# A change to a kernel

A Trainium2 kernel in raw Bass. Each change is traced through the code before it is run; then its result is given, and at the end why.

## The inputs

From the reference program:

~~~python
kernel_name = 'mk_sandwich_d1_jaxref_r8_2a0493'
~~~

The reference program's inputs, by name, type and shape:

~~~text
L0_attn_x: float32 [4, 512, 256]
L0_attn_Wq: float32 [2048, 256]
L0_attn_Wkv: float32 [256, 256]
L0_attn_Wkvh: float32 [32, 256]
L0_attn_Wg: float32 [32, 256]
L0_attn_Wout: float32 [256, 2048]
L0_ffn_router: float32 [256, 8]
L0_ffn_w_up_gate: float32 [8, 256, 352]
L0_ffn_w_down: float32 [8, 176, 256]
L0_ffn_shared_w_up_gate: float32 [256, 1408]
L0_ffn_shared_w_down: float32 [704, 256]
~~~

## The kernel

This version passes the check below. Parts that the changes do not touch are left out, as marked.

~~~python
from contextlib import ExitStack
import numpy as np
import concourse.bass as bass
from concourse import mybir
F32 = mybir.dt.float32
F32R = mybir.dt.float32r
BF16 = mybir.dt.bfloat16
U32 = mybir.dt.uint32
ALU = mybir.AluOpType
ACT = mybir.ActivationFunctionType
AX = mybir.AxisListType
P = 128
# ... lines 13 to 23 left out
def decoder_layer(nc, x, wq, w0, wout, cos_t, sin_t, ident, causal, before, iota8,
                  router, w_up, w_dn, sw_up, sw_dn, out, dims):
    B, SEQ, H, D, E, NE, NS, CAP, HID, SHID = dims
    T = B * SEQ
    TILES = T // P
    TPB = SEQ // P
# ... lines 30 to 61 left out
    out_v = out.rearrange("(b t p) e -> b p t e", p=P, t=TPB)
    with ExitStack() as ctx:
        def sem(name):
            return ctx.enter_context(nc.semaphore(name))
# ... lines 66 to 76 left out
        X_AT, XT_HI, XT_LO, Y_AT = 0, 16 * KB, 32 * KB, 48 * KB
# ... lines 78 to 89 left out
        x_sb = place("x_sb", X_AT, [TILES, E])
# ... lines 91 to 93 left out
        y_sb = place("y_sb", Y_AT, [TILES, E])
# ... lines 95 to 109 left out
        vp = place("vp", R2 + 32 * KB, [TILES, D])
# ... lines 111 to 131 left out
        xn2_after = place("xn2", R1, [TILES, E])
# ... lines 133 to 185 left out
        out_shift = place("out_shift", ROPE, [TILES])
# ... lines 187 to 190 left out
        stats = small("stats", [TILES, 6])
        mv = small("mv", [TILES, 2])
        eps_sb = small("eps_sb", [1])
        std, rstd, shift, var_eps = (small(n, [TILES]) for n in ("std", "rstd", "shift", "var_eps"))
        neg_half = small("neg_half", [TPB])
        neg_mean = small("neg_mean", [TILES])
        neg_max, row_sum = (small(n, [2, NT]) for n in ("neg_max", "row_sum"))
        row_inv, inv_t = (small(n, [2, NT, SQ]) for n in ("row_inv", "inv_t"))
        rt_raw = small("rt_raw", [EO, 32])
        rt_hi, rt_lo = (small(n, [EO, 32], F32R) for n in ("rt_hi", "rt_lo"))
        before_b, ones_b = (small(n, [P], BF16) for n in ("before_b", "ones_b"))
        iota_sb = small("iota_sb", [NE])
        chosen, counts = ([small(f"{n}{g}", [NE, TPB], BF16) for g in range(B)] for n in ("chosen", "counts"))
        same_expert = small("same_expert", [NE, TPB], BF16)
        gap, egap, den = (small(n, [TILES]) for n in ("gap", "egap", "den"))
        cw, pos, keep = (small(n, [2, TILES]) for n in ("cw", "pos", "keep"))
        at_in, at_out = (small(n, [2, TILES], U32) for n in ("at_in", "at_out"))
        id_in, rope_in, consts_in, w0_in = sem("id_in"), sem("rope_in"), sem("consts_in"), sem("w0_in")
        wq_in, wo_in = ([sem(f"{n}{c}") for c in range(WC)] for n in ("wq_in", "wo_in"))
        x_in = [sem(f"x_in{b}") for b in range(B)]
        x_in_rest = sem("x_in_rest")
        kh_row_in = [sem(f"kh_row_in{r}") for r in range(2)]
        kvh_stored = sem("kvh_stored")
        dve_c = sem("dve_c")
        w0_hi_ready, w0_split, rt_hi_ready, consts_made = (
            sem("w0_hi_ready"), sem("w0_split"), sem("rt_hi_ready"), sem("consts_made"))
        var_ready, std_ready, xn_ready = sem("var_ready"), sem("std_ready"), sem("xn_ready")
        rstd_ready, xshift_ready = sem("rstd_ready"), sem("xshift_ready")
        xt_psum, xt_hi_ready, xt_lo_ready = sem("xt_psum"), sem("xt_hi_ready"), sem("xt_lo_ready")
        k_psum, k_cos_ready, k_sin_ready, kt_ready = (
            sem("k_psum"), sem("k_cos_ready"), sem("k_sin_ready"), sem("kt_ready"))
        gate_psum, gate_copied, v_psum = sem("gate_psum"), sem("gate_copied"), sem("v_psum")
        v_ready = sem("v_ready")
        f_ready, hc_ready, vcol_psum, vcol_ready = sem("f_ready"), sem("hc_ready"), sem("vcol_psum"), sem("vcol_ready")
        wq_hi_ready, wq_ready, wo_hi_ready, wo_ready = (
            sem("wq_hi_ready"), sem("wq_ready"), sem("wo_hi_ready"), sem("wo_ready"))
        q_psum, q_cos_ready, q_sin_ready, q_sum_ready, q_hi_ready, q_ready = (
            sem("q_psum"), sem("q_cos_ready"), sem("q_sin_ready"), sem("q_sum_ready"),
            sem("q_hi_ready"), sem("q_ready"))
        kh_scaled, kh_hi_ready, kh_ready, k_lo_ready = (
            sem("kh_scaled"), sem("kh_hi_ready"), sem("kh_ready"), sem("k_lo_ready"))
        s_psum, max_ready, exp_ready, inv_ready = sem("s_psum"), sem("max_ready"), sem("exp_ready"), sem("inv_ready")
        inv_stored, inv_row_in = ([sem(f"{n}{r}") for r in range(2)] for n in ("inv_stored", "inv_row_in"))
        pt_psum, pt_first_ready, pt_second_ready, pt_rest_ready = (
            sem("pt_psum"), sem("pt_first_ready"), sem("pt_second_ready"), sem("pt_rest_ready"))
        o_psum, o_ready, o_hi_ready, o_lo_ready = sem("o_psum"), sem("o_ready"), sem("o_hi_ready"), sem("o_lo_ready")
        proj_psum, y_taken = sem("proj_psum"), sem("y_taken")
        y_n_ready, x2_ready = sem("y_n_ready"), sem("x2_ready")
        var2_ready, rstd2_ready, std2_ready, shift_ready = (
            sem("var2_ready"), sem("rstd2_ready"), sem("std2_ready"), sem("shift_ready"))
        xn2_ready, out_normed = sem("xn2_ready"), sem("out_normed")
        zeros_made, slots_cleared = sem("zeros_made"), sem("slots_cleared")
        sw_in, sdn_in, sw_split_hi, sw_split = sem("sw_in"), sem("sdn_in"), sem("sw_split_hi"), sem("sw_split")
        s_psum_g, s_silu, s_hid_ready, sy_psum, sy_taken = (
            sem("s_psum_g"), sem("s_silu"), sem("s_hid_ready"), sem("sy_psum"), sem("sy_taken"))
        logit_psum, logit_copied, token_psum = (
            sem("logit_psum"), sem("logit_copied"), sem("token_psum"))
        gap_ready, egap_ready, rows_known = sem("gap_ready"), sem("egap_ready"), sem("rows_known")
        chosen_ready, pos_psum, pos_taken, slots_ready = (
            sem("chosen_ready"), sem("pos_psum"), sem("pos_taken"), sem("slots_ready"))
        scattered = [sem("scattered0"), sem("scattered1"), sem("scattered_after")]
        token_taken = sem("token_taken")
        xg_in, up_in, dn_in = ([sem(f"{n}{r}") for r in range(2)] for n in ("xg_in", "up_in", "dn_in"))
        up_hi_ready, up_ready = sem("up_hi_ready"), sem("up_ready")
        xg_psum, xg_hi_ready, xg_ready = sem("xg_psum"), sem("xg_hi_ready"), sem("xg_ready")
        gu_psum, silu_ready, gu_free = sem("gu_psum"), sem("silu_ready"), sem("gu_free")
        shared_padded = sem("shared_padded")
        pad_ready, hid_hi_ready, hid_ready = sem("pad_ready"), sem("hid_hi_ready"), sem("hid_ready")
        dn_hi_ready, dn_ready = sem("dn_hi_ready"), sem("dn_ready")
# ... lines 260 to 266 stand in the diff
        def head(i):
            return i % H
        def batch(i):
            return i // H
        def back_step(b):
            return H * (b + 1) + 1
        WQ_FIRST = 2 * WCH
        WO_FIRST = 2
        def wq_part(h):
            return h // WCH if h < WQ_FIRST else h - WQ_FIRST + 2
        def wq_head(i):
            return i + WQ_FIRST if i + WQ_FIRST < H else None
        def wo_head(i):
            return i + WO_FIRST if i + WO_FIRST < H else None
        def y_tile(b, t):
            at = b * SEQ + t % 2 * E
            return y_back[:, t // 2, at:at + E]
        XG_BANKS = [(0, 0), (1, 1), (2, None)]
        XG_W = 4 * P
        def xg_src(bank):
            return ps[2][:, 0:EO * P].rearrange("p (o n) -> p o n", o=EO) if bank == 2 else ps[bank][:]
        def xg_dst(buf, o):
            return buf[:, :, XG_W:CAP] if o is None else buf[:, o, 0:XG_W]
        YO_BANKS = [(0, 2), (2, 2), (4, 1)]
        TURN_BANKS = [(4, 5), (6, 3), (7, 4), (6, 7)]
        GATE_BANK, KEY_BANK, VALUE_BANK = [2, 4, 5, 6], [1, 5, 6, 7], [7, 6, 7, 6]
        FACTOR_STEP = 7
        def turn_bank(b, o):
            return (1 if b < B - 1 else 0) + o
        ROUTED = 2
        SPARE = S_BANKS.index([1])
        SPARE_AT = 2 * P
        TURN_LOGITS, POSITIONS = 6, 9
        SCATTER_AT = [11, 13, 14, 15, 16, 17, 18, 19]
        def route_step(b):
            return back_step(b) + 13
        def routes(i):
            return [(b, i - route_step(b)) for b in range(ROUTED)]
        def quarter(n):
            return n % 2, n // 2 * 2
        def quarters(b, n):
            return B * EO + 4 * b + n
        def halves(b, n):
            return quarters(ROUTED, 0) + (b - ROUTED) * EO + n
        def scatters_of(b, i):
            at = [route_step(b) + n for n in SCATTER_AT]
            return [m for m in range(2 * TPB) if at[m] == i or (i == UNITS and at[m] >= UNITS)]
        LOGIT_BANK = [None, None, 4, 6]
        TOKEN_AT = [(3, SPARE_AT), (3, SPARE_AT), (6, 0), (7, 0)]
        POS_AT = 384
        def logit_parts(g):
            return 2 * (g + 1) if g < ROUTED else ROUTED + g + 1
        def group_tiles(g):
            return slice(g * TPB, (g + 1) * TPB)
        def xn2_tile(t):
            b = t // TPB
            return xn2_first[b][:, t % TPB, :] if b < ROUTED else xn2_after[:, t, :]
        def sw_cols(part, i):
            g, w = 2 * P * i, SHW[part][i]
            return ((g, g + w), (g + w, g + 2 * w)) if SHG[part][i] == 2 else ((g, g + 2 * w),)
        def sh_products(j, i, n):
            part = j // B
            return part * B * sum(SHG[0]) + j % B * sum(SHG[part]) + sum(SHG[part][:i]) + n
        def three_pass(pe, psum, w_hi, w_lo, m_hi, m_lo):
            for o in range(EO):
# ... lines 332 to 337 left out
        def _(sp):
            sp.dma_start(x_sb[:, 0:2, :], x_v[0, :, 0:2, :]).then_inc(x_in[0], 16)
            sp.dma_start(w0_raw[:], w0).then_inc(w0_in, 16)
            sp.dma_start(id_f[:], ident).then_inc(id_in, 16)
            for b in range(1, B):
                sp.dma_start(x_sb[:, b * TPB:(b + 1) * TPB, :], x_v[b]).then_inc(x_in[b], 16)
# ... lines 344 to 360 left out
                elif i >= 2 + PLAIN:
                    sp.wait_ge(k_lo_ready, i - 1 - PLAIN)
                row = batch(i) * 2 * H + head(i)
                sp.dma_start(kh_row[:, i % 2, :], kvh_dram[row:row + 1, :].to_broadcast([P, SEQ])) \
                    .then_inc(kh_row_in[i % 2], 16)
            def spread_inverse(i):
                sp.wait_ge(inv_ready, i + 1)
                sp.dma_start(inv_dram[i].rearrange("(t g c) -> g t c", t=NT, c=SQ),
                             inv_t[0:P:SQ, i % 2, :, :]).then_inc(inv_stored[i % 2], 16)
                sp.wait_ge(inv_stored[i % 2], 16 * (i // 2 + 1))
                if i >= 2:
                    sp.wait_ge(o_ready, i - 1)
                sp.dma_start(inv_row[:, i % 2, :], inv_dram[i:i + 1, :].to_broadcast([P, SEQ])) \
                    .then_inc(inv_row_in[i % 2], 16)
            for i in range(2):
                load_kh_row(i)
            def load_shared(part):
                for n, a, at, p_, a2, at2, w in RUNS:
                    if p_ == part:
                        wide, wide2 = min(P, SHID - a * P), SHW[part][a2]
                        src = sw_up[n][:, :, 2 * P * a:2 * P * a + 2 * wide].rearrange("p o (k w) -> p o k w", k=2)
                        dst = sw_raw[part][:, :, 2 * P * a2:2 * P * a2 + 2 * wide2].rearrange("p o (k w) -> p o k w", k=2)
                        for o in range(EO):
                            sp.dma_start(dst[:, o, :, at2:at2 + w], src[:, o, :, at:at + w]).then_inc(sw_in, 16)
            for i in range(2, 5):
                load_kh_row(i)
                if i == 3:
                    spread_inverse(0)
            spread_inverse(1)
            for i in range(UNITS):
                if i == FACTOR_STEP - 1:
                    sp.wait_ge(hc_ready, 2)
                    sp.dma_start(kvh_dram[2 * H:, :], hc_t[2 * H:, :]).then_inc(kvh_stored, 16)
                if i == FACTOR_STEP:
                    sp.wait_ge(kvh_stored, 32)
                    load_shared(0)
                if i + 5 < UNITS:
                    load_kh_row(i + 5)
                if 4 <= i < 12:
                    if i == 4:
                        sp.wait_ge(zeros_made, 1)
                    n = i - 4
                    sp.dma_start(xg_dram.rearrange("(p s) e -> p s e", p=P)[:, n * 5:(n + 1) * 5, :],
                                 zeros[:].unsqueeze(1).to_broadcast([P, 5, E])).then_inc(slots_cleared, 16)
                if i + 2 < UNITS:
                    spread_inverse(i + 2)
            sp.wait_ge(proj_psum, UNITS)
            for n, a, at, part, a2, at2, w in RUNS:
                sp.dma_start(sdn_sb[at2:at2 + w, part, a2, :], sw_dn[at:at + w, n, a, :]).then_inc(sdn_in, 16)
            sp.sem_inc(yo_stored, 16)
            def load_expert(e, r):
                sp.dma_start(up_raw[:, r, :, :], w_up[bass.ds(e, 1), :, :, :].rearrange("n p o c -> (n p) o c")) \
                    .then_inc(up_in[r], 16)
            def load_down(e, r):
                sp.dma_start(dn_sb[:, r, :, :], w_dn[bass.ds(e, 1), :, :, :].rearrange("n p k c -> (n p) k c")) \
                    .then_inc(dn_in[r], 16)
            def load_slots(e, r):
                sp.dma_start(xg[:, r, :, :], xg_dram[bass.ds(e * CAP, CAP), :].rearrange("(p s) e -> p s e", p=P)) \
                    .then_inc(xg_in[r], 16)
            for e in range(2):
                load_expert(e, e)
                load_down(e, e)
            load_shared(1)
            for b in range(ROUTED):
                sp.wait_ge(scattered[b], 2 * TPB * 16)
# ... lines 426 to 433 stand in the diff
                    e = e0 + r
                    if not last:
                        sp.wait_ge(xg_psum, 3 * e + 3)
                        load_slots(e + 2, r)
                        sp.wait_ge(up_ready, e + 1)
                        load_expert(e + 2, r)
                    sp.wait_ge(yo_ready, 3 * e + 6)
                    sp.dma_start(yg_dram[bass.ds(e * CAP, CAP), :].rearrange("(p s) e -> p s e", p=P), yo) \
                        .then_inc(yo_stored, 16)
                    if not last:
                        load_down(e + 2, r)
# ... lines 445 to 451 stand in the diff
            act.dma_start(x_sb[:, 2:TPB, :], x_v[0, :, 2:TPB, :]).then_inc(x_in_rest, 16)
            act.dma_start(wq_raw[:, 0:WCH, :].rearrange("p h (o d) -> p h o d", o=EO),
                          wq[0:WCH].rearrange("h p o d -> p h o d")).then_inc(wq_in[0], 16)
            act.dma_start(cos_sb, cos_t).then_inc(rope_in, 16)
            act.dma_start(sin_sb[0:64, :], sin_t[64:P, :]).then_inc(rope_in, 16)
            act.dma_start(sin_sb[64:P, :], sin_t[0:64, :]).then_inc(rope_in, 16)
            def std_of_first():
                act.wait_ge(var_ready, 1)
                act.activation(std[:, 0:TPB], mv[:, 0:TPB, 1], ACT.Sqrt, bias=eps_sb[:, 0:1]).then_inc(std_ready, 1)
            def normalize_x(b):
                act.wait_ge(xshift_ready, b)
                if b >= 2:
                    act.wait_ge(xt_psum, (b - 1) * EO)
                for t in range(TPB):
                    g = b * TPB + t
                    act.activation(xn[:, b % 2, t, :], x_sb[:, g, :], ACT.Identity, scale=rstd[:, g:g + 1],
                                   bias=shift[:, g:g + 1]).then_inc(xn_ready, 1)
            def head_of(b):
                for o in range(EO):
                    act.wait_ge(xt_psum, b * EO + o + 1)
                    act.copy(xt_hi[:, o, tok(b)], ps[TURN_BANKS[b][o]][:]).then_inc(xt_hi_ready, 1)
            def gates_of(b):
                act.wait_ge(gate_psum, b + 1)
                rows, src = slice(2 * H * b, 2 * H * (b + 1)), ps[GATE_BANK[b]]
                if b:
                    act.copy(kvh_t[rows, :], src[0:2 * H, :])
                    act.copy(f_t[rows, :], src[2 * H:4 * H, :]).then_inc(gate_copied, 1)
                else:
                    act.activation(f_t[rows, :], src[2 * H:4 * H, :], ACT.Sigmoid).then_inc(gate_copied, 1)
            def sigmoids():
                act.wait_ge(gate_copied, B)
                act.wait_ge(hc_ready, 1)
                act.activation(f_t, f_t, ACT.Sigmoid).then_inc(f_ready, 1)
            def values_of(b):
                act.wait_ge(v_psum, b + 1)
                act.copy(vp[:, b * TPB:(b + 1) * TPB, :], ps[VALUE_BANK[b]][:]).then_inc(v_ready, 1)
            def head_of_wq(h0, h1):
                act.wait_ge(wq_in[h0 // WCH], 16)
                act.copy(wq_hi[:, h0:h1, :, :].rearrange("p h o d -> p (h o d)"),
                         wq_raw[:, h0:h1, :].rearrange("p h n -> p (h n)")).then_inc(wq_hi_ready, 1)
            def head_of_wo(h):
                act.wait_ge(wo_in[h // WCH], 16)
                act.copy(wo_hi[:, h, :], wo_raw[:, h, :]).then_inc(wo_hi_ready, 1)
            def exps(i, groups=range(3)):
                for k in groups:
                    tiles = S_BANKS[k]
                    act.wait_ge(max_ready, 3 * i + (k + 1))
                    if i >= 2:
                        act.wait_ge(pt_psum, 3 * (i - 1))
                    for nt in tiles:
                        bank, at = s_slot(nt)
                        w = P * (nt + 1)
                        ins = act.activation(prob[:, i % 2, ROW_AT[nt]:ROW_AT[nt] + w], ps_s[bank][:, at:at + w], ACT.Exp,
                                             scale=-1.0, bias=neg_max[:, i % 2, nt:nt + 1], accum_out=row_sum[:, i % 2, nt:nt + 1])
                    ins.then_inc(exp_ready, 1)
            def first_turned(i):
                act.wait_ge(pt_psum, 3 * i + 1)
                if i >= 2:
                    act.wait_ge(o_psum, i - 1)
                col = batch(i) * H + head(i)
                act.activation(pt[:, i % 2, COL_AT[0]:COL_AT[0] + SEQ], ps_pt[0][:], ACT.Copy,
                               scale=vcol[:, 0, col:col + 1]).then_inc(pt_first_ready, 1)
            def second_turned(i):
                col = batch(i) * H + head(i)
                act.wait_ge(pt_psum, 3 * i + 2)
# ... lines 517 to 537 left out
            def x_normed(b, tiles=range(TPB)):
# ... lines 539 to 546 left out
                for t in tiles:
                    g = b * TPB + t
                    act.activation(xn2_tile(g), x_sb[:, g, :], ACT.Identity, scale=rstd[:, g:g + 1],
# ... lines 550 to 642 left out
            def first_sum(j):
                for half in range(2):
                    act.wait_ge(sy_psum, 2 * j + half + 1)
                    t = j * TPB + 2 * half
                    act.copy(y_sb[:, t:t + 2, :].rearrange("p t e -> p (t e)"), ps[6 + half][:]).then_inc(sy_taken, 1)
# ... lines 648 to 665 left out
            def expert_steps(e0, last):
                for r in range(2):
# ... lines 668 to 678 left out
                    for k, (t0, n) in enumerate(YO_BANKS):
                        act.wait_ge(yo_psum, 3 * e + (k + 1))
                        act.copy(yo[:, t0:t0 + n, :], ps[6 + k % 2][:, 0:n * E]).then_inc(yo_ready, 1)
# ... lines 682 to 692 left out
            for n, (t0, t1) in enumerate(LAST_LN):
# ... lines 694 to 696 left out
                act.activation(std[:, t0:t1], mv[:, t0:t1, 1], ACT.Sqrt, bias=eps_sb[:, 0:1]).then_inc(std2_ready, 1)
                act.wait_ge(shift_ready, B + n + 1)
                for t in range(t0, t1):
                    act.activation(y_sb[:, t, :], y_sb[:, t, :], ACT.Identity, scale=rstd[:, t:t + 1],
                                   bias=out_shift[:, t:t + 1]).then_inc(out_normed, 1)
        @block.tensor
        def _(pe):
# ... lines 704 to 832 left out
            def turn_quarter(b, n):
                o, t0 = quarter(n)
                pe.wait_ge(xn2_ready, b * TPB + t0 + 2)
                for t in range(t0, t0 + 2):
                    at = SPARE_AT + (t - t0) * P
# ... lines 838 to 1003 left out
            def expert_down(e):
                pe.wait_ge(dn_ready, e + 1)
                for k, (t0, n) in enumerate(YO_BANKS):
# ... lines 1007 to 1009 left out
                    for q in range(n):
                        ts = slice((t0 + q) * P, (t0 + q + 1) * P)
# ... lines 1012 to 1043 left out
        def _(dve):
# ... lines 1045 to 1056 left out
            def stats_of_x(b):
                ts = slice(b * TPB, (b + 1) * TPB)
                dve.wait_ge(x_in[b], 16)
                for t in range(b * TPB, (b + 1) * TPB):
                    if t == 2:
                        dve.wait_ge(x_in_rest, 16)
                    ins = dve.bn_stats(stats[:, t, :], x_sb[:, t, :])
# ... lines 1064 to 1066 left out
                if b:
                    done(ins)
                    dve.tensor_scalar(neg_mean[:, ts], mv[:, ts, 0], -1.0, None, ALU.mult)
                    dve.tensor_scalar(var_eps[:, ts], mv[:, ts, 1], EPS, None, ALU.add).then_inc(var_ready, 1)
                else:
                    ins.then_inc(var_ready, 1)
            def normalize_first():
                dve.wait_ge(std_ready, 1)
                done(dve.reciprocal(rstd[:, 0:TPB], std[:, 0:TPB]))
                for t in range(TPB):
                    dve.tensor_scalar(xn[:, 0, t, :], x_sb[:, t, :], mv[:, t, 0:1], rstd[:, t:t + 1],
# ... lines 1078 to 1102 left out
            def sums_of_gates(k):
# ... lines 1104 to 1107 left out
                dve.tensor_tensor_scan(hc_t[0:n, :], ones_t[0:n, :], kvh_t[0:n, :], 0.0, ALU.mult, ALU.add).then_inc(hc_ready, 1)
# ... lines 1109 to 1115 left out
            def maxima(i, groups=range(3)):
                for k in groups:
                    dve.wait_ge(s_psum, 3 * i + (k + 1))
                    for nt in S_BANKS[k]:
                        bank, at = s_slot(nt)
                        s_ = ps_s[bank][:, at:at + P * (nt + 1)]
                        ins = dve.tensor_tensor_reduce(s_, s_, causal_row[:, (NT - 1 - nt) * P:], 1.0, BIG, ALU.add, ALU.min,
# ... lines 1123 to 1154 left out
            def tile_stats(t0, t1, src):
                for t in range(t0, t1):
                    ins = dve.bn_stats(stats[:, t, :], src(t))
                done(ins)
            def mean_and_var(t0, t1):
                for t in range(t0, t1):
                    ins = dve.bn_aggr(mv[:, t, :], stats[:, t, :])
                return ins
            def variances(b):
                t0, t1 = b * TPB, (b + 1) * TPB
                done(mean_and_var(t0, t1))
                dve.tensor_scalar(var_eps[:, t0:t1], mv[:, t0:t1, 1], EPS, None, ALU.add).then_inc(var2_ready, 1)
# ... lines 1167 to 1174 left out
            def stats_of_x2(b):
                dve.wait_ge(x2_ready, 2 * b + (2 if b < B - 1 else 1))
                tile_stats(b * TPB, (b + 1) * TPB, lambda t: x_sb[:, t, :])
# ... lines 1178 to 1217 left out
            def choose(g):
# ... lines 1219 to 1227 left out
                done(dve.tensor_tensor(chosen[g][:].rearrange("p e t -> p t e"), oh[:, 0, :, :], oh[:, 1, :, :], ALU.add))
                ins = dve.tensor_tensor_scan(counts[g][:].rearrange("p e t -> p (e t)"),
                                             same_expert[:].rearrange("p e t -> p (e t)"),
                                             chosen[g][:].rearrange("p e t -> p (e t)"), 0.0, ALU.mult, ALU.add)
                if g:
                    done(ins)
                    ins = dve.tensor_tensor(counts[g][:], counts[g][:],
                                            counts[g - 1][:, :, TPB - 1:TPB].to_broadcast([P, NE, TPB]), ALU.add)
                ins.then_inc(chosen_ready, 1)
            def find_slots(g):
# ... lines 1238 to 1246 left out
                done(dve.tensor_reduce(pos[:, :, ts], pos_oh[:], AX.X, ALU.add))
                expert_of = top_f[:, :, 0:2].rearrange("p t k -> p k t")
                dve.scalar_tensor_tensor(slot[:], expert_of, float(CAP), pos[:, :, ts], ALU.mult, ALU.add)
                done(dve.tensor_scalar(keep[:, :, ts], pos[:, :, ts], float(CAP), None, ALU.is_lt))
                done(dve.scalar_tensor_tensor(slot_in[:], keep[:, :, ts], -SKIP, slot[:], ALU.mult, ALU.add))
                dve.tensor_scalar(at_in[:, :, ts], slot_in[:], SKIP, None, ALU.add).then_inc(slots_ready, 1)
                done(dve.tensor_scalar(pos[:, :, ts], pos[:, :, ts], float(CAP - 1), None, ALU.min))
                dve.scalar_tensor_tensor(at_out[:, :, ts], expert_of, float(CAP), pos[:, :, ts], ALU.mult, ALU.add) \
# ... lines 1255 to 1345 left out
            def shared_sum(j, halves=range(2)):
                for half in halves:
                    dve.wait_ge(sy_psum, 2 * j + half + 1)
                    t = (j % B) * TPB + 2 * half
                    dst = y_sb[:, t:t + 2, :].rearrange("p t e -> p (t e)")
                    dve.tensor_tensor(dst, ps[6 + half][:], dst, ALU.add).then_inc(sy_taken, 1)
# ... lines 1352 to 1363 left out
            done(dve.tensor_tensor(x_sb[:, (B - 1) * TPB:, :].rearrange("p (o t) e -> p o (t e)", o=EO),
                                   x_sb[:, (B - 1) * TPB:, :].rearrange("p (o t) e -> p o (t e)", o=EO),
                                   y_back[:, :, tok(B - 1)], ALU.add))
            dve.sem_inc(x2_ready, 1)
# ... lines 1368 to 1379 left out
            dve.wait_ge(egap_ready, 1)
            done(dve.tensor_scalar(den[:], egap[:], 1.0, None, ALU.add))
            done(dve.reciprocal(cw[:, 0, :], den[:]))
            done(dve.tensor_tensor(cw[:, 1, :], cw[:, 0, :], egap[:], ALU.mult))
            done(dve.tensor_tensor(cw[:], cw[:], keep[:], ALU.mult))
            def expert_rest(e):
                for k, (bank, o) in enumerate(XG_BANKS):
                    dve.wait_ge(xg_hi_ready, 3 * e + (k + 1))
                    dve.tensor_tensor(xg_dst(xg_lo, o), xg_src(bank), xg_dst(xg_hi, o).bitcast(F32),
                                      ALU.subtract).then_inc(xg_ready, 1)
            def expert_steps(e0, last):
                for r in range(2):
                    e = e0 + r
                    for c in range(2):
                        m = 2 * e + c
                        cs = slice(c * HC, (c + 1) * HC)
                        dve.wait_ge(silu_ready, 2 * m + 1)
                        dve.tensor_tensor(hid2[0:H2, c, :], sg2[0:H2, c, :], ps[5][64:64 + H2, 0:HC],
                                          ALU.mult).then_inc(gu_free, 1)
                        dve.wait_ge(gu_free, 2 * m + 3)
                        dve.tensor_copy(hid2_both[0:H2, cs], hid2[0:H2, c, :]).then_inc(hid_hi_ready, 1)
                        dve.wait_ge(hid_hi_ready, 2 * m + 1)
                        dve.tensor_tensor(hid2_both[LO:LO + H2, cs], hid2[0:H2, c, :],
                                          hid2_both[0:H2, cs].bitcast(F32), ALU.subtract).then_inc(hid_ready, 1)
                        dve.wait_ge(silu_ready, 2 * m + 2)
                        dve.wait_ge(gu_psum, 3 * m + 3)
                        dve.tensor_tensor(hid[:, c, :], sg[:, c, :], ps[4][:, 0:HC], ALU.mult).then_inc(gu_free, 1)
                        dve.wait_ge(gu_free, 2 * m + 4)
                        dve.tensor_copy(hid_hi[:, cs], hid[:, c, :]).then_inc(hid_hi_ready, 1)
                        dve.wait_ge(hid_hi_ready, 2 * m + 2)
                        dve.tensor_tensor(hid_lo[:, cs], hid[:, c, :], hid_hi[:, cs].bitcast(F32),
                                          ALU.subtract).then_inc(hid_ready, 1)
                    if not (last and r == 1):
                        expert_rest(e + 1)
            dve.sem_inc(gu_free, 2)
            dve.memset(sdn_sb[SHW[1][SH - 1]:, 1, SH - 1, :], 0.0).then_inc(shared_padded, 1)
            dve.memset(dn2_lo[0:LO + H2, :].bitcast(F32), 0.0).then_inc(pad_ready, 1)
            dve.memset(hid2_both[32:LO, :].bitcast(F32), 0.0).then_inc(pad_ready, 1)
            dve.wait_ge(pad_ready, 2)
            expert_rest(0)
            with dve.Fori(0, NE // 2 - 1) as pair:
                expert_steps(pair * 2, False)
            expert_steps(NE - 2, True)
            split_shared(1)
            for r in range(2):
                dve.memset(s_hid[SHW[1][SH - 1]:, r, SH - 1, :], 0.0).then_inc(shared_padded, 1)
            def routed_sum(pair, after_shared=False):
                if after_shared:
                    dve.wait_ge(sy_taken, 2 * B + pair + 1)
                for k in range(2):
                    for t in range(2 * pair, 2 * pair + 2):
                        g = 4 * pair + 2 * k + t % 2
                        dve.wait_ge(got_in[g % GR], 16 * (g // GR + 1))
                        if k == 1:
                            dve.wait_ge(got_used, g - 1)
                        dve.scalar_tensor_tensor(y_sb[:, t, :], got[:, g % GR, :], cw[:, k, t:t + 1], y_sb[:, t, :],
                                                 ALU.mult, ALU.add).then_inc(got_used, 1)
                dve.wait_ge(got_used, 4 * (pair + 1))
            def piece_stats(n):
                t0, t1 = LAST_LN[n]
                dve.wait_ge(sy_taken, 2 * B + t1 // 2)
                tile_stats(t0, t1, lambda t: y_sb[:, t, :])
                mean_and_var(t0, t1).then_inc(var2_ready, 1)
            def piece_scale(n):
                ts = slice(*LAST_LN[n])
# ... lines 1445 to 1450 stand in the diff
            shared_hidden(B + 1, [1, 2])
            routed_sum(1)
            shared_sum(B)
            piece_stats(0)
            routed_sum(2)
            shared_hidden(B + 2)
            routed_sum(3)
            piece_scale(0)
            shared_sum(B + 1)
            piece_stats(1)
            routed_sum(4)
            shared_hidden(B + 3)
            routed_sum(5)
            piece_scale(1)
            shared_sum(B + 2)
            piece_stats(2)
            routed_sum(6)
            piece_scale(2)
            shared_sum(2 * B - 1, [0])
            piece_stats(B - 1)
            shared_sum(2 * B - 1, [1])
            piece_scale(B - 1)
# ... lines 1473 to 1478 stand in the diff
            pool.wait_ge(w0_hi_ready, 1)
            pool.wait_ge(xn_ready, TPB)
            pool.tensor_tensor(w0_lo[:], w0_raw[:], w0_hi[:].bitcast(F32), ALU.subtract).then_inc(w0_split, 1)
            def rest_of_wq(h0, h1):
                pool.wait_ge(wq_hi_ready, wq_part(h0) + 1)
                hs = slice(h0, h1)
                pool.tensor_tensor(wq_lo[:, hs, :, :].rearrange("p h o d -> p (h o d)"),
                                   wq_raw[:, hs, :].rearrange("p h n -> p (h n)"),
                                   wq_hi[:, hs, :, :].bitcast(F32).rearrange("p h o d -> p (h o d)"),
                                   ALU.subtract).then_inc(wq_ready, 1)
            def inverse_std(b):
                ts = slice(b * TPB, (b + 1) * TPB)
                pool.wait_ge(var_ready, b + 1)
                pool.tensor_tensor(rstd[:, ts], var_eps[:, ts], neg_half[:], ALU.pow).then_inc(rstd_ready, 1)
                pool.wait_ge(rstd_ready, b)
                pool.tensor_tensor(shift[:, ts], neg_mean[:, ts], rstd[:, ts], ALU.mult).then_inc(xshift_ready, 1)
            def constants():
                pool.wait_ge(consts_in, 4 * 16)
                pool.tensor_scalar(before_b[:], before_f[:], -1.0, None, ALU.add)
                pool.tensor_copy(rt_hi[:], rt_raw[:]).then_inc(rt_hi_ready, 1)
                pool.wait_ge(rt_hi_ready, 1)
                pool.tensor_tensor(rt_lo[:], rt_raw[:], rt_hi[:].bitcast(F32), ALU.subtract)
                pool.memset(causal_row[:, 0:SEQ - P], 0.0)
                pool.tensor_scalar(causal_row[:, SEQ - P:], causal_f[:], -1.0, None, ALU.mult).then_inc(consts_made, 1)
            def roped_keys(b):
                pool.wait_ge(k_sin_ready, b + 1)
                pool.wait_ge(k_cos_ready, b + 1)
                pool.tensor_tensor(kt[:, tok(b)], k_cos[:], k_sw[:], ALU.add).then_inc(kt_ready, 1)
            def rotate(i):
                pool.wait_ge(q_cos_ready, i + 1)
                pool.wait_ge(q_sin_ready, i + 1)
                if i < PLAIN:
                    pool.tensor_tensor(q_rot[:, i, :], q_cos[:], q_sw[:], ALU.add).then_inc(q_ready, 1)
                else:
                    pool.tensor_tensor(q_sw[:], q_cos[:], q_sw[:], ALU.add).then_inc(q_sum_ready, 1)
            def rest_of_queries(i):
                pool.wait_ge(q_hi_ready, i + 1 - PLAIN)
                pool.tensor_tensor(q_lo[:, i % 2, :], q_sw[:], q_hi[:, i % 2, :].bitcast(F32), ALU.subtract) \
                    .then_inc(q_ready, 1)
            def rest_of_keys(i):
                pool.wait_ge(kh_hi_ready, i + 1 - PLAIN)
                pool.tensor_tensor(k_lo[:, i % 2, :], kh_row[:, i % 2, :], k_hi[:, i % 2, :].bitcast(F32), ALU.subtract) \
                    .then_inc(k_lo_ready, 1)
            def scale_keys(i):
                pool.wait_ge(kh_row_in[i % 2], 16 * (i // 2 + 1))
                pool.tensor_tensor(kh_row[:, i % 2, :], kt[:, tok(batch(i))], kh_row[:, i % 2, :], ALU.mult) \
                    .then_inc(kh_scaled, 1)
            def rest_of_output(i):
                pool.wait_ge(o_hi_ready, i + 1)
                pool.tensor_tensor(o_lo[:, i % 2, :], o_t[:], o_hi[:, i % 2, :].bitcast(F32), ALU.subtract) \
                    .then_inc(o_lo_ready, 1)
            def add_y(b, half):
                pool.wait_ge(y_n_ready, TPB * b + 2 * half + 2)
                t0 = b * TPB + 2 * half
                xs = x_sb[:, t0:t0 + 2, :].rearrange("p t e -> p (t e)")
                pool.tensor_tensor(xs, xs, y_back[:, half, tok(b)], ALU.add).then_inc(x2_ready, 1)
            def inverse_std2(b, k):
                pool.wait_ge(var2_ready, 2 * b + k + 1)
                ts = slice(b * TPB, (b + 1) * TPB)
                pool.tensor_tensor(rstd[:, ts], var_eps[:, ts], neg_half[:], ALU.pow).then_inc(rstd2_ready, 1)
            def scatter(b, m):
                t, k = b * TPB + m // 2, m % 2
                pool.indirect_dma_start(
                    xg_dram[:, :], bass.IndirectOffsetOnAxis(ap=at_in[:, k, t:t + 1], axis=0), xn2_tile(t),
                    None, bounds_check=NE * CAP - 1, oob_is_err=False).then_inc(scattered[min(b, ROUTED)], 16)
# ... lines 1544 to 1562 left out
            rest_of_wq(WCH, 2 * WCH)
            roped_keys(2)
            rest_of_queries(2)
            for i in range(UNITS):
                if i:
                    rest_of_output(i - 1)
                if i + 3 < UNITS:
                    scale_keys(i + 3)
                    rotate(i + 3)
                if i == 0:
                    roped_keys(B - 1)
                    pool.wait_ge(kt_ready, B)
                if i + 3 < UNITS:
                    rest_of_keys(i + 3)
                for b in range(B - 1):
                    n = i - back_step(b)
                    if n == 2 or n == 9:
                        inverse_std2(b, n // 9)
                    if n == 5 or n == 7:
                        add_y(b, n // 7)
                for b in range(ROUTED):
                    scatters(b, i)
                if i + 3 < UNITS:
                    rest_of_queries(i + 3)
                if i and wq_head(i - 1) is not None:
                    rest_of_wq(wq_head(i - 1), wq_head(i - 1) + 1)
            rest_of_output(UNITS - 1)
            for b in range(ROUTED):
                scatters(b, UNITS)
            inverse_std2(B - 1, 0)
            for b in range(ROUTED, B):
                pool.wait_ge(slots_ready, b + 1)
                for m in range(2 * TPB):
                    if b == ROUTED and m == TPB:
                        inverse_std2(B - 1, 1)
                    scatter(b, m)
            def split_up(e, r, first):
                hi, lo = up_hl[r]
                pool.wait_ge(up_in[r], 8 * (e - r) + 16)
                if not first:
                    pool.wait_ge(gu_free, 4 * e - 2)
                pool.tensor_copy(hi, up_raw[:, r, :, :]).then_inc(up_hi_ready, 1)
                pool.wait_ge(up_hi_ready, e + 1)
                pool.tensor_tensor(lo, up_raw[:, r, :, :], hi.bitcast(F32), ALU.subtract).then_inc(up_ready, 1)
            def rest_of_down(e, r):
                pool.wait_ge(dn_hi_ready, e + 1)
                pool.tensor_tensor(dn_lo, dn_sb[:, r, 0, :], dn_hi.bitcast(F32), ALU.subtract)
                pool.tensor_tensor(dn2_lo[0:H2, :], dn_sb[0:H2, r, 1, :], dn2_both[0:H2, :].bitcast(F32),
                                   ALU.subtract).then_inc(dn_ready, 1)
            pool.wait_ge(s_psum_g, sh_products(B, 0, 0))
            pool.wait_ge(pad_ready, 1)
            for e in range(NE + 1):
                if e < NE:
                    split_up(e, e % 2, e < 2)
                if e:
                    rest_of_down(e - 1, (e - 1) % 2)
            pool.wait_ge(scattered[ROUTED], 2 * (TILES - ROUTED * TPB) * 16)
            pool.wait_ge(rows_known, B)
            pool.wait_ge(yo_stored, 16 * NE + 16)
            for g in range(2 * TILES):
                k, t = g // 2 % 2, g // 4 * 2 + g % 2
                if g >= GR:
                    pool.wait_ge(got_used, g - GR + 1)
                pool.indirect_dma_start(
# ... lines 1627 to 1638 stand in the diff
    from concourse import mybir as _mybir
    from concourse.bass_utils import run_bass_kernel_spmd as _run
    x, wq, wkv, wkvh, wg, wout, router, w_ug, w_dn, sw_ug, sw_dn = (_np.asarray(inputs[n]) for n in (
        "L0_attn_x", "L0_attn_Wq", "L0_attn_Wkv", "L0_attn_Wkvh", "L0_attn_Wg", "L0_attn_Wout", "L0_ffn_router",
        "L0_ffn_w_up_gate", "L0_ffn_w_down", "L0_ffn_shared_w_up_gate", "L0_ffn_shared_w_down"))
    B, SEQ, E = x.shape
    D = wkv.shape[0] // 2
    H = wq.shape[0] // D
    NE, HID = w_dn.shape[:2]
    J = sw_dn.shape[0]
    NS = 2
    EO = E // 128
    CAP = int(_np.ceil(B * SEQ * 2 / NE * 1.25))
    H2, SHID = HID - 128, J // NS
    def rows(a):
        return a.reshape(EO, 128, -1).transpose(1, 0, 2)
    ug = _np.zeros((NE, E, 2 * 128 + 64 + H2), x.dtype)
    gate, up = w_ug[:, :, :HID], w_ug[:, :, HID:]
    ug[:, :, 0:128], ug[:, :, 128:256] = gate[:, :, :128], up[:, :, :128]
    ug[:, :, 256:256 + H2], ug[:, :, 320:320 + H2] = gate[:, :, 128:], up[:, :, 128:]
    dn = _np.zeros((NE, 128, 2, E), x.dtype)
    dn[:, :, 0], dn[:, :H2, 1] = w_dn[:, :128], w_dn[:, 128:]
    tiles = [(i, min(128, SHID - i)) for i in range(0, SHID, 128)]
    sug = _np.stack([rows(_np.concatenate([sw_ug[:, q + n * SHID + i:q + n * SHID + i + w]
                                           for i, w in tiles for q in (0, J)], axis=1)) for n in range(NS)])
    sdn = _np.zeros((128, NS, len(tiles), E), x.dtype)
    for n in range(NS):
        for a, (i, w) in enumerate(tiles):
            sdn[:w, n, a] = sw_dn[n * SHID + i:n * SHID + i + w]
    pad = _np.zeros((E, 128 - 4 * H), x.dtype)
    w0 = _np.concatenate([wkv.T, wkvh.T, wg.T, pad], axis=1)
    f32 = _np.float32
    inv = (f32(10000.0) ** (-_np.arange(0, D, 2, dtype=f32) / f32(D))).astype(f32)
    ang = _np.arange(SEQ, dtype=f32)[:, None] * inv[None, :]
    cos, sin = _np.cos(ang).T, _np.sin(ang).T
    n = _np.arange(128)
    arrays = {
        "x": x.reshape(B * SEQ, E),
        "wq": wq.reshape(H, D, EO, 128).transpose(0, 3, 2, 1),
        "w0": rows(w0),
        "wout": wout.reshape(E, H, D).transpose(1, 2, 0),
        "cos_t": _np.concatenate([cos, cos]).astype(f32),
        "sin_t": _np.concatenate([-sin, sin]).astype(f32),
        "ident": _np.eye(128, dtype=f32),
        "causal": _np.where(n[None, :] > n[:, None], f32(-1e30), f32(0)).astype(f32),
        "before": (n[:, None] < n[None, :]).astype(f32),
        "iota8": _np.tile(_np.arange(NE, dtype=f32), (128, 1)),
        "router": rows(_np.concatenate([router, _np.zeros((E, 32 - NE), router.dtype)], axis=1)),
        "w_up": ug.reshape(NE, EO, 128, -1).transpose(0, 2, 1, 3),
        "w_dn": dn,
        "sw_up": sug,
        "sw_dn": sdn,
    }
    arrays = {f"in_{k}_dram": _np.ascontiguousarray(a) for k, a in arrays.items()}
    nc = _bacc.Bacc("TRN2", target_bir_lowering=False, num_devices=1)
    args = [nc.dram_tensor(k, a.shape, _mybir.dt.from_np(a.dtype), kind="ExternalInput").ap() for k, a in arrays.items()]
    out = nc.dram_tensor("out_0_dram", (B * SEQ, E), _mybir.dt.from_np(x.dtype), kind="ExternalOutput").ap()
    decoder_layer(nc, *args, out, (B, SEQ, H, D, E, NE, NS, CAP, HID, SHID))
    r = _run(nc, [arrays], core_ids=[0])
    return r.results[0]["out_0_dram"].reshape(B, SEQ, E)
~~~

## The check

Each version is built for the chip and then run in the instruction-level simulator with its race detector on. The run must end, and the outputs must be finite and agree with the reference within bounds. A version can fail by a data race, a semaphore race, a deadlock, NaN or inf, wrong values, a read of memory that it has not written, or a refusal by the build. The simulator fills memory that was never written with NaN and refuses most reads of bytes that still belong to an earlier tile.

## Change 1, to the kernel above

~~~diff
--- before.py
+++ after.py
@@ -260,7 +260,9 @@
         yo_psum, yo_ready, yo_stored = sem("yo_psum"), sem("yo_ready"), sem("yo_stored")
         got_in = [sem(f"got_in{r}") for r in range(GR)]
         got_used = sem("got_used")
+        out_ready = sem("out_ready")
         stored, x2_stored = sem("stored"), sem("x2_stored")
+        ADDED = 2
         LAST_LN = [(b * TPB, (b + 1) * TPB) for b in range(B - 1)] + [(t, t + 2) for t in (TILES - 4, TILES - 2)]
         def tok(b):
             return slice(b * SEQ, (b + 1) * SEQ)
@@ -426,8 +428,7 @@
             sp.wait_ge(scattered[ROUTED], 2 * (TILES - ROUTED * TPB) * 16)
             for e in range(2):
                 load_slots(e, e)
-            sp.wait_ge(x2_ready, 2 * B - 1)
-            for b in range(B):
+            for b in range(ADDED):
                 sp.dma_start(out_v[b], x_sb[:, b * TPB:(b + 1) * TPB, :]).then_inc(x2_stored, 16)
             def expert_steps(e0, last):
                 for r in range(2):
@@ -445,7 +446,11 @@
             with sp.Fori(0, NE // 2 - 1) as pair:
                 expert_steps(pair * 2, False)
             expert_steps(NE - 2, True)
-            sp.wait_ge(x2_stored, 16 * B)
+            for t0, t1 in LAST_LN[ADDED:]:
+                b = t0 // TPB
+                sp.wait_ge(out_ready, t1 - ADDED * TPB)
+                sp.dma_start(out_v[b, :, t0 - b * TPB:t1 - b * TPB, :], y_sb[:, t0:t1, :]).then_inc(stored, 16)
+            sp.wait_ge(x2_stored, 16 * ADDED)
             sp.wait_ge(stored, 16 * len(LAST_LN))
         @block.scalar
         def _(act):
@@ -1445,6 +1450,10 @@
                 dve.wait_ge(std2_ready, n + 1)
                 done(dve.reciprocal(rstd[:, ts], std[:, ts]))
                 shift_of(ts, out_shift)
+            def add_x(t0, t1):
+                for t in range(t0, t1):
+                    dve.wait_ge(out_normed, t + 1)
+                    dve.tensor_tensor(y_sb[:, t, :], x_sb[:, t, :], y_sb[:, t, :], ALU.add).then_inc(out_ready, 1)
             shared_hidden(B)
             shared_hidden(B + 1, [0])
             routed_sum(0)
@@ -1473,6 +1482,7 @@
             routed_sum(7, True)
             piece_stats(B)
             piece_scale(B)
+            add_x((B - 2) * TPB, TILES)
         @block.gpsimd
         def _(pool):
             pool.memset(zeros[:], 0.0).then_inc(zeros_made, 1)
@@ -1627,12 +1637,10 @@
                     got[:, g % GR, :], None, yg_dram[:, :],
                     bass.IndirectOffsetOnAxis(ap=at_out[:, k, t:t + 1], axis=0),
                     bounds_check=NE * CAP - 1, oob_is_err=False).then_inc(got_in[g % GR], 16)
-            pool.wait_ge(x2_stored, 16 * B)
-            for t0, t1 in LAST_LN:
-                b = t0 // TPB
-                pool.wait_ge(out_normed, t1)
-                pool.dma_start(out_v[b, :, t0 - b * TPB:t1 - b * TPB, :], y_sb[:, t0:t1, :],
-                               accum_op=ALU.add).then_inc(stored, 16)
+            pool.wait_ge(x2_stored, 16 * ADDED)
+            for b in range(ADDED):
+                pool.wait_ge(out_normed, (b + 1) * TPB)
+                pool.dma_start(out_v[b], y_sb[:, b * TPB:(b + 1) * TPB, :], accum_op=ALU.add).then_inc(stored, 16)
 def kernel(**inputs):
     import numpy as _np
     import concourse.bacc as _bacc
~~~

### Trace

1. The diff, hunk by hunk.
   - New semaphore `out_ready`, constant `ADDED = 2`.
   - SP drops `wait_ge(x2_ready, 2 * B - 1)` and stores only batches 0 and 1 of `x_sb` to `out_v`, on `x2_stored`.
   - The SP tail stores `y_sb` pieces `LAST_LN[2:]` to `out_v` on `stored`, gated by `out_ready`. Its `x2_stored` wait shrinks to `16 * ADDED`.
   - DVE gains `add_x`, which waits on `out_normed`, adds `x_sb` into `y_sb` and increments `out_ready`.
   - DVE calls `add_x((B - 2) * TPB, TILES)` last.
   - Pool accumulates only batches 0 and 1 by DMA, after `x2_stored` reaches `16 * ADDED`.

2. Sizes. `SCATTER_AT` has 8 entries for `2 * TPB`, so TPB = 4. `LOGIT_BANK` has one entry per batch, so B = 4 and TILES = 16. `LAST_LN` is (0,4), (4,8), (8,12), (12,14), (14,16), five pieces. `LAST_LN[2:]` covers tiles 8 to 15, `add_x(8, 16)` covers the same tiles, and the pool covers 0 to 7. Every output tile is produced once.

3. Can the SP store of `x_sb` tiles 0 to 7 run before those tiles hold x + attention, now that the `x2_ready` wait is gone? The writers are the pool's `add_y(b, half)`, two increments per batch. Just before, SP waits `scattered[b]` at `2 * TPB * 16` = 128 for b = 0, 1, and `scattered[ROUTED]` at 2 * 8 * 16 = 256. A scatter sends `xn2_tile(t)`, which `x_normed` computes from `x_sb`. `stats_of_x2(b)` waits `x2_ready` at 2 for b = 0 and 4 for b = 1. From it follow variance, `rstd2_ready`, normalisation, logits, `chosen_ready` and `slots_ready`. Parts of that chain are left out, but its data flow passes through both adds. The scatter completions therefore come after the `x_sb` writes, and the removed wait was needed for batch 3 at most, which this loop no longer touches.

4. Does anything else rewrite `x_sb` before the late DVE read of tiles 8 to 15? `x_sb` is 16 * 256 * 4 = 16 KiB at `X_AT = 0`, ending where `XT_HI` starts. The old version stored it asynchronously, with completion visible through `x2_stored`. The printed waits on it are the pool's, after all the gathers, and SP's at the end. The placements in the omitted lines are not visible, and no printed line shows a reuse.

5. Are the `x_sb` operands of `add_x` ordered on DVE? Batch 2 comes from the pool; `stats_of_x2(2)` on DVE waits `x2_ready` at 6, all pool increments from batches 0 to 2. Batch 3 is written by DVE itself under `done(...)`, followed by `dve.sem_inc(x2_ready, 1)`. The Trainium skill's VectorE page says the DRAIN does not protect a same-engine read after write and that a semaphore does; `done` wraps that producer in the passing code's idiom on `dve_c`, and many instructions with waits lie between.

6. Run `add_x`. t = 8 waits `out_normed` 9, t = 11 waits 12, t = 15 waits 16. ACT increments `out_normed` once per tile in order 0 to 15, on the ACTIVATE that writes `y_sb[:, t, :]`. Value 9 therefore means tile 8 is written, and DVE reads and overwrites it only then. ACT does not reread the tile. The two inputs are full-partition SBUF operands starting in the same quadrant, the dtype is F32, and the in-place output matches its second input exactly, as in `routed_sum`.

7. Can DVE and ACT block each other? ACT needs `shift_ready` B + n + 1 for piece n, and the DVE supplies the scales in `piece_scale(0)` to `piece_scale(B)`. All five calls precede `add_x`. ACT needs nothing from `out_ready`. DVE has nothing after `add_x` that another engine requires except `out_ready`. No cycle.

8. SP thresholds: `t1 - 8` gives 4, 6, 8. DVE posts exactly 8, in order. At 4, tiles 8 to 11 are complete; at 6, 12 and 13; at 8, 14 and 15. Slices: (8,12) gives b = 2, columns 0:4; (12,14) gives b = 3, 0:2; (14,16) gives b = 3, 2:4. Source and destination are both [128, n, 256]. Later tiles written during an earlier store are disjoint bytes.

9. Is SP stuck ahead of someone who needs it? Its new waits stand after both expert loops, so every `yo_stored` increment that the pool's gathers need has been issued. Routed sums, statistics and `out_normed` then follow. The chain ends in SP without returning to it.

10. Pool tail. `x2_stored` receives 2 * 16 = 32, and both waits ask 32, the full total. That page's neighbour on DMA in the Trainium skill says an accumulating DMA must wait for the earlier DMA's full semaphore; value 32 does that for both batches. Then `out_normed` 4 and 8 cover tiles 0 to 3 and 4 to 7, which `add_x` never writes. The plain SP stores go to `out_v[2]` and `out_v[3]`, the accumulates to `out_v[0]` and `out_v[1]`; there is no overlap in DRAM.

11. `stored` is now incremented by two queues: pool 2 * 16 and SP 3 * 16, total 80. The only printed wait is `16 * len(LAST_LN)` = 80, on SP. Could a subset meet it? No, every increment is required, so arrival order does not matter. Mixed sources on one semaphore also occur with `x2_ready` and `sy_taken`. A left-out wait on `x2_stored` at 64 would hang, but none is printed.

12. Values: out = x + normalised y, one fp32 add in either form. Tiles 8 to 15 no longer get x by the store and no longer get an accumulate, so x is counted once. The change adds one semaphore.

13. Weighing: the riskiest new access is the DVE read of `x_sb` and in-place write of `y_sb`, closed by `dve.wait_ge(out_normed, t + 1)` and the earlier `x2_ready` waits; the removed SP wait is covered by the `scattered` waits. The remaining doubt is the left-out placement lines. The forecast is a pass.

Verdict before the run: it passes the check (chance of passing: 90 in 100).

### Result

The version failed with a semaphore race.

~~~text
SemaphoreRace: SP (I-805) increments semaphore 251:stored from 32 to 48 and is not ordered after Pool (I-12002)'s wait for it >= 32, which can be met by Pool (I-11986) (incremented it to 16), Pool (I-11988) (incremented it to 32) and also by Pool (I-11988) (incremented it to 32) and this update: on hardware the wait may pass after either.
~~~

## Trying a fix

The message sets SP's `stored` increment from 32 to 48 against a Pool wait for 32. Pool's two accumulates supply 16 and 32. No printed Pool line waits on `stored`; that wait likely belongs to left-out or generated code at Pool's end, counting Pool's own DMAs. The change's SP line `.then_inc(stored, 16)` set it off: its three stores wait only for `out_ready`, so one can land before the second accumulate and make 32 in its place. The full total of 80 protects only SP's last wait. The repair must keep SP off Pool's count. `x2_stored` already belongs to SP and needs no further semaphore, but Pool waits for 32 there too; SP must therefore wait for those 32 before adding its 48.

~~~diff
--- before.py
+++ after.py
@@ -447,10 +447,11 @@
                 expert_steps(pair * 2, False)
             expert_steps(NE - 2, True)
+            sp.wait_ge(x2_stored, 16 * ADDED)
             for t0, t1 in LAST_LN[ADDED:]:
                 b = t0 // TPB
                 sp.wait_ge(out_ready, t1 - ADDED * TPB)
-                sp.dma_start(out_v[b, :, t0 - b * TPB:t1 - b * TPB, :], y_sb[:, t0:t1, :]).then_inc(stored, 16)
-            sp.wait_ge(x2_stored, 16 * ADDED)
-            sp.wait_ge(stored, 16 * len(LAST_LN))
+                sp.dma_start(out_v[b, :, t0 - b * TPB:t1 - b * TPB, :], y_sb[:, t0:t1, :]).then_inc(x2_stored, 16)
+            sp.wait_ge(x2_stored, 16 * len(LAST_LN))
+            sp.wait_ge(stored, 16 * ADDED)
         @block.scalar
         def _(act):
~~~

Only Pool's two accumulates now raise `stored`, so 32 has one meaning. On `x2_stored`, SP's later increments follow the two that Pool's wait counts, because SP waits for 32 first; the final totals are 80 and 32. The early wait depends only on stores already issued, so it adds no cycle. The remaining risk is a left-out wait or a second fault in the placements that the first race hid. A pass is likely. Chance of passing: 88 in 100.

The patched version passed the check.

The pass confirms that keeping SP's stores off `stored` removes the race, though the patched version was not run on a chip. The patch cures the fault. The diff prints Pool's code to its last line, and no wait on `stored` follows the accumulates there, so the wait is not in left-out Pool code; that the build adds it is an inference. The message's second set is I-11988 and SP's update, so the accumulate that it leaves out is the first, not the second as written above.

## Why change 1 failed

The rule that decides the case is that an increment which a wait does not count must be ordered after that wait or after the increments that it counts. The message applies it, and the Trainium skill's DMA page likewise warns that two in-flight DMAs sharing a semaphore can pass a wait early. Before the change, only Pool incremented `stored`.

Harm on a chip is unclear (not run): Pool's wait could pass before one of its two accumulates had landed, yet SP's last wait needs all five DMAs. What follows Pool's wait is not printed.

The trace in hindsight. Step 11 went wrong. It saw the two queues on `stored` and closed with "The only printed wait is `16 * len(LAST_LN)` = 80". That proves SP's wait safe, but assumes that no wait at a smaller total exists for either queue's own DMAs. The printed `.then_inc(stored, 16)` on an SP store and on a Pool accumulate, with nothing ordering the two queues' increments, showed that every partial total from 16 to 64 was ambiguous.

The step also leaned on "Mixed sources on one semaphore also occur with `x2_ready` and `sy_taken`". Those carry engine increments, not DMA completions from two queues, and their waits were never compared with this case. Step 13 then ranked the `y_sb` access as riskiest and left `stored` out. The totals in step 11 are right, as are the `out_ready` thresholds 4, 6 and 8 in step 8. The patched version leaves both the `out_ready` waits and `add_x` as they were.

To carry over. When a change moves some of a kernel's DMAs to another queue, check each wait on a completion semaphore that both queues now increment: every increment that the wait does not count must be ordered after the wait or after the increments that it counts. A final wait for the full total does not clear waits at smaller values, including ones that no printed line shows.
